# A change to a kernel

A Trainium2 kernel in raw Bass. Each change is traced through the code before it is run; then its result is given, and at the end why.

## The inputs

From the reference program:

~~~python
kernel_name = 'mk_hybrid_d2_jaxref_r8_256fc8'
~~~

The reference program's inputs, by name, type and shape:

~~~text
L0_attn_a_x: float32 [2, 1024, 128]
L0_attn_a_w_in: float32 [384, 128]
L0_attn_a_w_out: float32 [128, 128]
L0_attn_b_norm1_w: float32 [128]
L0_attn_b_norm2_w: float32 [128]
L0_attn_b_g_wq: float32 [128, 128]
L0_attn_b_g_kv_down: float32 [128, 32]
L0_attn_b_g_k_up: float32 [32, 32]
L0_attn_b_g_v_up: float32 [32, 32]
L0_attn_b_g_wo: float32 [128, 128]
L0_attn_b_l_wq: float32 [128, 128]
L0_attn_b_l_wk: float32 [128, 32]
L0_attn_b_l_wv: float32 [128, 32]
L0_attn_b_l_wo: float32 [128, 128]
L0_ffn_w_freq_real: float32 [128, 128]
L0_ffn_w_freq_imag: float32 [128, 128]
L0_ffn_bias: float32 [128]
L1_attn_a_W: float32 [128, 128]
L1_attn_a_b: float32 [128]
L1_attn_b_sf_w: float32 [128, 128]
L1_attn_b_sf_b: float32 [128]
L1_attn_b_mask: float32 [128, 128]
L1_attn_b_wq: float32 [128, 128]
L1_attn_b_bq: float32 [128]
L1_attn_b_wk: float32 [128, 128]
L1_attn_b_bk: float32 [128]
L1_attn_b_wv: float32 [128, 128]
L1_attn_b_bv: float32 [128]
L1_attn_b_wo: float32 [128, 128]
L1_attn_b_bo: float32 [128]
L1_attn_b_ff1_w: float32 [512, 128]
L1_attn_b_ff1_b: float32 [512]
L1_attn_b_ff2_w: float32 [128, 512]
L1_attn_b_ff2_b: float32 [128]
L1_attn_b_g1: float32 [128]
L1_attn_b_b1: float32 [128]
L1_attn_b_g2: float32 [128]
L1_attn_b_b2: float32 [128]
L1_attn_b_g3: float32 [128]
L1_attn_b_b3: float32 [128]
L1_ffn_input_ids: int32 [2, 64]
L1_ffn_gate_w: float32 [16, 128]
L1_ffn_gate_b: float32 [16]
L1_ffn_w13: float32 [16, 128, 128]
L1_ffn_w2: float32 [16, 128, 64]
L1_ffn_w13_s: float32 [128, 128]
L1_ffn_w2_s: float32 [128, 64]
~~~

## The kernel

This version passes the check below. Parts that the changes do not touch are left out, as marked.

~~~python
from contextlib import ExitStack
import numpy as np
import concourse.bass as bass
from concourse import mybir
F32 = mybir.dt.float32
BF16 = mybir.dt.bfloat16
BF16_NP = mybir.dt.np(BF16)
ALU = mybir.AluOpType
ACT = mybir.ActivationFunctionType
AX = mybir.AxisListType
B, S, E = 2, 1024, 128
T = B * S
CH = 512
NC = T // CH
CB = S // CH
P = 128
H, D = 16, E // 16
KVH = 4
G = 4
NG = H // G
KT = S // P
VW = 2 * D
ROWS = 9 * D
PAD = 64
SL = S + PAD
XROWS = 16
WIN_A, WIN_L = 64, 32
W_A, W_L = P + WIN_A, P + WIN_L
NEG = -1e30
SCALE = float(1.0 / np.sqrt(np.float32(D)))
NE, INTER, TOPK = 16, 64, 4
ROUTE = 2.5
NPAIR = NE // 2
FF = 4 * E
NORMS = 13
LANE = 20
AW, AG, AL, AR = 0, 1, 2, 3
GQA = (False, True, True, False)
ROPE = (False, True, True, False)
U_AW, U_F0, U_AG, U_AL, U_F1, U_LOC, U_M0, U_SF, U_AR, U_FF, U_M1 = range(11)
R_AW, R_AG, R_AL, R_LOC, R_AR = range(5)
RECIP_OF = {AW: R_AW, AG: R_AG, AL: R_AL, AR: R_AR}
WCOLS = [
# ... lines 44 to 51 left out
VCOLS = ["n1", "n2", "f_b", "loc_b", "sf_b", "r_bq", "r_bk", "r_bo", "ff1_b0", "ff1_b1", "ff1_b2", "ff1_b3",
         "ff2_b", "g1", "b1", "g2", "b2", "g3", "b3"]
CCOLS = [("dft_c", 128), ("dft_s", 128), ("dft_ns", 128), ("idft_c", 128), ("idft_ns", 128), ("ident", 128),
         ("center", 128), ("mean", 128), ("ones", 128), ("head_q", 128), ("head_k", 32), ("offdiag", 128),
         ("near", P * (2 * KT - 1))]
BCOLS = [("ident", 128), ("band_q", 2 * W_A), ("band_a", 2 * W_A), ("band_l", 2 * W_L), ("causal", 128),
         ("spread", NPAIR * 128)]
def columns(spec):
    at, out = 0, {}
    for name, n in spec:
        out[name] = (at, at + n)
        at += n
    return out, at
WAT, WN = columns(WCOLS)
CAT, CN = columns(CCOLS)
BAT, BN = columns(BCOLS)
VAT = {name: i for i, name in enumerate(VCOLS)}
def build(nc, xt, wp, vp, cp, bp, rope_q, rope_k, bias_q, bias_k, out):
    ctx = ExitStack()
    with ctx:
        def sb(name, shape, dt):
            return ctx.enter_context(nc.sbuf_tensor(name, shape, dt))
        def sem(name):
            return ctx.enter_context(nc.semaphore(name))
# ... lines 76 to 78 left out
        wsb = sb("wsb", [P, WN], F32)
        vsb = sb("vsb", [P, len(VCOLS)], F32)
        csb = sb("csb", [P, CN], F32)
        bsb = sb("bsb", [P, BN], BF16)
        eps = sb("eps", [P, 2], F32)
        fm = sb("fm", [P, 128], F32)
        g_kv = sb("g_kv", [P, 96], F32)
        ropeq = sb("ropeq", [P, 2, S], F32)
        ropek = sb("ropek", [KVH * D, 2, S], F32)
        nsq = sb("nsq", [P, NC, CH], F32)
        nrr = sb("nrr", [P, NC, CH], F32)
        vf = sb("vf", [P, B * KT, H, VW], F32)
        aux = sb("aux", [P, 6 * CH], F32)
        mxq = sb("mxq", [P, B, G * KT], F32)
        mxt = sb("mxt", [G * KT, B, 2, P], F32)
        mxp = sb("mxp", [G * KT, B, 3, P], BF16)
        stf = sb("stf", [P, B * G * (S + SL) // 2], F32)
        work = sb("work", [P, 16 * CH], F32)
        qst = stf[:, 0:B * G * S // 2].bitcast(BF16).rearrange("p (b g s) -> p b g s", b=B, g=G)
        kst = stf[:, B * G * S // 2:].bitcast(BF16).rearrange("p (b g s) -> p b g s", b=B, g=G)
        oev = aux[:, 0:4 * CH].rearrange("p (b s) -> p b s", b=B)
        vg = aux[:, 4 * CH:6 * CH].rearrange("p (b t g v) -> p b t g v", b=B, t=KT, g=G)
        prob = work[:].rearrange("p (s g w) -> p s g w", s=2, g=G)
        wbf = work[:, 0:12 * CH].bitcast(BF16).rearrange("p (t b i s) -> p t b i s", t=2, b=B, i=3)
        qf = work[:, 12 * CH:14 * CH].rearrange("p (m s) -> p m s", m=2)
        rem = work[:, 14 * CH:16 * CH].rearrange("p (m s) -> p m s", m=2)
        rope_t = aux[:].rearrange("p (m k s) -> p m k s", m=2, k=3)
        ot = stf[:, 0:T]
        dt_ = stf[:, T:2 * T]
        rcp = work[:, 0:12 * CH].rearrange("p (k c s) -> p k c s", k=3, c=NC)
        xtr = stf[:, 0:T]
        zr = stf[:, T:2 * T].rearrange("p (t d) -> p t d", t=B * KT)
        dacc = stf[:, 2 * T:3 * T]
        dloc = stf[:, 3 * T:4 * T]
        comb = stf[:, 0:T // 2].bitcast(BF16)
        moe = work[:, 0:12 * CH].rearrange("p (k m s) -> p k m s", k=6, m=2)
        rt = stf[:, T:T + 2048]
        ffh = work[:, 0:8 * CH].rearrange("p (m k s) -> p m k s", m=2, k=4)
        ps = ctx.enter_context(nc.psum_tensor("ps", [P, 8, CH], F32))
        def bank(i):
            return ps[:, i, :]
        def two(i):
            return ps[:, i:i + 2, :].rearrange("p a s -> p (a s)")
        def w_(name, rows=P):
            a, b = WAT[name]
            return wsb[0:rows, a:b]
        def c_(name, rows=P):
            a, b = CAT[name]
            return csb[0:rows, a:b]
        def b_(name):
            a, b = BAT[name]
            return bsb[:, a:b]
        def v_(name, rows=P):
            return vsb[0:rows, VAT[name]:VAT[name] + 1]
        def ch(t, c):
            return t[:, c * CH:(c + 1) * CH]
        scr_q = nc.dram_tensor("scr_q", (B, NG, 3, D, G * S), BF16, kind="Internal").ap()
        scr_k = nc.dram_tensor("scr_k", (B, NG, 3, D, G * SL), BF16, kind="Internal").ap()
        scr_kg = nc.dram_tensor("scr_kg", (B, KVH, 3, D, SL), BF16, kind="Internal").ap()
        scr_o = nc.dram_tensor("scr_o", (NG, P, T), F32, kind="Internal").ap()
# ... lines 139 to 147 left out
        n_sq = sem("norm_squared")
        n_var = sem("norm_variance")
        n_ln = sem("norm_log")
        n_r = sem("norm_factor")
        n_half = sem("norm_scaled")
        n_z = sem("norm_done")
        s_lin = sem("layer_out")
        s_res = sem("residual_done")
        s_mid = sem("residual_mid")
        p_mm = sem("proj_in_psum")
        p_t = sem("rope_products")
        p_rot = sem("rope_sum")
        p_sq = sem("head_squares")
        p_var = sem("head_variance")
        p_ln = sem("head_log")
        p_r = sem("head_factor")
        p_f = sem("proj_float")
        p_fn = sem("proj_normed")
        p_1 = sem("part_1")
        p_r1 = sem("rest_1")
        p_2 = sem("part_2")
        p_3 = sem("part_3")
        p_v = sem("values_in_psum")
        p_vf = sem("values_copied")
        s_pad = sem("key_padding_stored")
        s_scr = [sem(f"parts_stored{b}") for b in range(B)]
        s_ol = [sem(f"attention_out_loaded{b}") for b in range(B)]
        d_add = sem("denominator_guarded")
        d_ln = sem("denominator_log")
        d_0 = sem("reciprocal_guess")
        d_u = sem("reciprocal_product")
        d_v = sem("reciprocal_done")
        d_o = sem("attention_normed")
        l_xt = sem("loc_transformed")
        l_xc = sem("loc_transformed_copied")
        l_tr = sem("loc_transposed")
        l_tc = sem("loc_transposed_copied")
        l_s = sem("loc_scores")
        l_w = sem("loc_weighted")
        l_th = sem("loc_tanh")
        l_e = sem("loc_exp")
        l_p = sem("loc_diagonal_cleared")
        l_acc = sem("loc_sum")
        l_pv = sem("loc_values")
        l_den = sem("loc_denominator")
        m_log = sem("route_logits")
        m_e = sem("route_exp")
        m_d = sem("route_step")
        m_t = sem("route_transposed")
        m_c = sem("route_part")
        m_cs = sem("route_stack")
        m_gu = sem("expert_gate_up")
        m_sg = sem("expert_silu")
        m_su = sem("expert_product")
        m_h = sem("expert_hidden")
# ... lines 203 to 206 left out
        A = []
        for a, tag in enumerate(("win", "glob", "loc", "relu")):
            A.append(dict(
                stack=[sem(f"{tag}_stack_loaded{b}") for b in range(B)],
                vg=[sem(f"{tag}_values_ready{b}") for b in range(B)],
                unit=[sem(f"{tag}_unit{i}") for i in range(3)],
                soft=[sem(f"{tag}_probs{i}") for i in range(3)],
                pv=[sem(f"{tag}_pv{i}") for i in range(2)],
                oev=[sem(f"{tag}_out_copied{b}") for b in range(B)],
                st=[sem(f"{tag}_out_stored{b}") for b in range(B)],
            ))
# ... lines 218 to 223 left out
        def nrm(n):
            return [
                (x, z, "ln", None, None, (s_x, None)),
                (x, z, "ln", None, None, (s_res, U_AW)),
# ... lines 228 to 239 left out
        N_OF = {AW: 0, AG: 3, AL: 4, AR: 10}
        def wait_source(eng, n, c):
            s, k = nrm(n)[5]
            eng.wait_ge(s, 16 * NC if k is None else 4 * k + c + 1)
        def outputs(u, c):
            return 4 * (u - (u > U_LOC)) + c + 1
        def pieces(step, g):
            if step < 4:
                return [(step, P * step, P * step, CH), (step, CH, CH, S)]
            if step == 4:
                return [(5, 5 * P, 0, 3 * P), (7, 7 * P, 3 * P, 4 * P), (4, 4 * P, CH, S)]
            return [(6, 6 * P, 2 * P * g, 2 * P * g + 2 * P)]
        STEPS = 6
        UNITS = 5 * G + 1
        @block.sync
        def _(sp):
# ... lines 256 to 263 left out
            def rope_load(i):
                sp.dma_start(ropeq[:], rope_q[i].rearrange("k p s -> p k s")).then_inc(s_rope, 16)
                sp.dma_start(ropek[:], rope_k[i].rearrange("k p s -> p k s")).then_inc(s_rope, 16)
            def store_parts(a, b):
                for i in range(3):
                    for t in range(2):
                        rows = KVH * D if t and GQA[a] else P
                        dst = scr_q if t == 0 else (scr_kg if GQA[a] else scr_k)
                        done = 8 * a + 2 * (CB * b + CB - 1) + t + 1
                        sp.wait_ge([p_1, p_2, p_3][i], done)
                        if dst is scr_kg:
                            to = dst[b, :, i].rearrange("g d s -> d g s")[:, :, PAD:SL]
                        else:
                            to = dst[b, :, i].rearrange("g d (h s) -> g (d h) s", h=G)
                            if t:
                                to = to[:, :, PAD:SL]
                        sp.dma_start(to, wbf[0:rows, t, b, i]).then_inc(s_scr[b], 16)
                sp.wait_ge(s_scr[b], 16 * 6 * (a + 1))
            def load_stacks(a, g, b):
                q = A[a]
                parts = scr_q[b, bass.ds(g, 1)].rearrange("g i d s -> (g i) d s")
                for i in range(3):
                    sp.dma_start(qst[3 * D * i:3 * D * (i + 1), b].rearrange("p h s -> p (h s)"),
                                 parts[i:i + 1].broadcast_to([3, D, G * S])).then_inc(q["stack"][b], 16)
                nh = 1 if GQA[a] else G
                parts = (scr_kg if GQA[a] else scr_k)[b, bass.ds(g, 1)].rearrange("g j d s -> g (j d) s")
                sp.dma_start(kst[0:ROWS, b, 0:nh, :].rearrange("p h s -> p (h s)"),
                             parts.broadcast_to([3, 3 * D, nh * SL])).then_inc(q["stack"][b], 16)
                if a == AW:
                    sp.dma_start(qst[ROWS:ROWS + XROWS, b], bias_q[:, bass.ds(G * g, G), :])\
                      .then_inc(q["stack"][b], 16)
                    sp.dma_start(kst[ROWS:ROWS + XROWS, b], bias_k[:, bass.ds(G * g, G), :])\
                      .then_inc(q["stack"][b], 16)
            def load_max(g, b):
                sp.wait_ge(w_n, 4 * (2 * g + b + 1))
                for i in range(3):
                    r = ROWS + XROWS - 3 + i
                    sp.dma_start(qst[r:r + 1, b].rearrange("p g s -> p (g s)"), mxp[:, b, i, :]).then_inc(w_l[b], 16)
            def store_out(a, g, b):
                q = A[a]
                sp.wait_ge(q["oev"][b], g + 2)
                sp.dma_start(scr_o[bass.ds(g, 1), :, b * S:(b + 1) * S].rearrange("g p s -> (g p) s"),
                             oev[:, b, :]).then_inc(q["st"][b], 16)
            def attention(a):
                q = A[a]
                for b in range(B):
                    sp.sem_inc(q["st"][b], 16)
                if a != AW:
                    sp.wait_ge(s_zero, a)
                for b in range(B):
                    store_parts(a, b)
                    load_stacks(a, 0, b)
                def body(g, last):
                    if a == AW:
                        load_max(g, 0)
                        load_max(g, 1)
                    for b in range(B):
                        store_out(a, g, b)
                        if not last:
                            if a in (AW, AL):
                                sp.wait_ge(q["unit"][1], 8 * g + 4 * b + 4)
                            else:
                                sp.wait_ge(q["unit"][2], 14 * g + 7 * b + 7)
                            load_stacks(a, g + 1, b)
                with sp.Fori(0, NG - 1) as g:
                    body(g, False)
                body(NG - 1, True)
                for b in range(B):
                    sp.wait_ge(q["st"][b], 16 * (NG + 1))
                    for k, t in enumerate((ot, dt_)):
                        src = scr_o.rearrange("g (q r) s -> (g q) r s", q=G)[:, k * D:(k + 1) * D, b * S:(b + 1) * S]
                        sp.dma_start(t[:, b * S:(b + 1) * S], src).then_inc(s_ol[b], 16)
            sp.wait_ge(s_set, 1)
            zeros = stf[0:B * NG * 3 * D // 2, 0:G * PAD].bitcast(BF16)
            sp.dma_start(scr_k.rearrange("b g i d (h s) -> (b g i d h) s", h=G)[:, 0:PAD], zeros).then_inc(s_pad, 16)
            sp.dma_start(scr_kg.rearrange("b g i d s -> (b g i d) s")[:, 0:PAD],
                         zeros[:, 0:2 * PAD]).then_inc(s_pad, 16)
            sp.wait_ge(s_pad, 32)
            attention(AW)
            rope_load(0)
            attention(AG)
            sp.wait_ge(p_t, 8)
            rope_load(1)
            attention(AL)
            attention(AR)
            for c in range(NC):
                sp.wait_ge(s_res, 4 * U_M1 + c + 1)
                sp.dma_start(out[:, c * CH:(c + 1) * CH], ch(x, c)).then_inc(s_out, 16)
            sp.wait_ge(s_out, 16 * NC)
        @block.gpsimd
        def _(pool):
            def rest_of(a):
                def third(m):
                    k = 8 * a + m
                    c, t = m // 2, m % 2
                    r = KVH * D if t and GQA[a] else P
                    pool.wait_ge(p_2, k + 1)
                    part = wbf[0:r, t, c // CB, :, (c % CB) * CH:(c % CB + 1) * CH]
                    nc.gpsimd.tensor_tensor(part[:, 2], rem[0:r, t], part[:, 1], ALU.subtract).then_inc(p_3, 1)
                for m in range(2 * NC + 1):
# ... lines 364 to 374 left out
            def group_values(a):
                q = A[a]
                pool.wait_ge(p_vf, 4 * (a + 1))
                pool.wait_ge(p_3, 8 * (a + 1))
                nvh, nh = (1, 1) if GQA[a] else (G, G)
                with pool.Fori(0, NG) as g:
                    for b in range(B):
                        pool.wait_ge(q["oev"][b], g + 1)
                        nc.gpsimd.tensor_copy(vg[:, b, :, 0:nh, :],
                                              vf[:, b * KT:(b + 1) * KT, bass.ds(nvh * g, nvh), :])\
                            .then_inc(q["vg"][b], 1)
            def reciprocal(i):
                for c in range(NC):
                    d = ch(dloc if i == R_LOC else dt_, c)
                    pool.wait_ge(d_0, 4 * i + c + 1)
                    nc.gpsimd.tensor_tensor(rcp[:, 1, c], d, rcp[:, 0, c], ALU.mult).then_inc(d_u, 1)
            def attention(a):
                if a != AW:
                    pool.wait_ge(s_res, 4 * {AG: U_AW, AL: U_AG, AR: U_M0}[a] + 4)
                    nc.gpsimd.memset(stf[64:P, :], 0.0).then_inc(s_zero, 1)
                    pool.wait_ge(s_zero, a)
                rest_of(a)
                group_values(a)
                reciprocal(RECIP_OF[a])
            pool.wait_ge(s_cst, 48)
            attention(AW)
            attention(AG)
            attention(AL)
            for v in range(B * KT):
                t = v % KT
                blk = work[:, (4 + v % 2) * S + t * P:(4 + v % 2) * S + (t + 1) * P]
                pool.wait_ge(l_e, v + 1)
                nc.gpsimd.tensor_tensor(blk, blk, c_("offdiag"), ALU.mult).then_inc(l_p, 1)
            reciprocal(R_LOC)
            attention(AR)
        @block.scalar
        def _(act):
            def norm(n):
                src, _, kind, _, _, _ = nrm(n)
                for c in range(NC):
                    i = 4 * n + c
                    if kind == "ln":
                        act.wait_ge(n_cen, i + 1 - 4 * (n > 3) - 4 * (n > 4))
                        nc.scalar.activation(nsq[:, c], bank(c), ACT.Square).then_inc(n_sq, 1)
                    else:
                        wait_source(act, n, c)
                        nc.scalar.activation(nsq[:, c], ch(src, c), ACT.Square).then_inc(n_sq, 1)
                e = eps[:, 0:1] if kind == "ln" else eps[:, 1:2]
                for c in range(NC):
                    i = 4 * n + c
                    act.wait_ge(n_var, i + 1)
                    nc.scalar.activation(nrr[:, c], bank(4 + c), ACT.Ln, bias=e).then_inc(n_ln, 1)
                    act.wait_ge(n_ln, i + 1)
                    nc.scalar.activation(nrr[:, c], nrr[:, c], ACT.Exp, scale=-0.5).then_inc(n_r, 1)
            def parts_of(a):
                def part(m, n):
                    c, t = m // 2, m % 2
                    r = KVH * D if t and GQA[a] else P
                    return wbf[0:r, t, c // CB, n, (c % CB) * CH:(c % CB + 1) * CH]
                def first(m):
                    t = m % 2
                    r = KVH * D if t and GQA[a] else P
                    if ROPE[a]:
                        act.wait_ge(p_fn, 8 * (a - 1) + m + 1)
                    else:
                        act.wait_ge(p_f, (8 if a == AR else 0) + m + 1)
                    nc.scalar.activation(part(m, 0), qf[0:r, t], ACT.Copy).then_inc(p_1, 1)
                def second(m):
                    t = m % 2
                    r = KVH * D if t and GQA[a] else P
                    act.wait_ge(p_r1, 8 * a + m + 1)
                    nc.scalar.activation(part(m, 1), rem[0:r, t], ACT.Copy).then_inc(p_2, 1)
# ... lines 447 to 469 left out
            def parts_are_stored(a):
                for b in range(B):
                    act.wait_ge(s_scr[b], 16 * 6 * (a + 1))
            def band_soft(a):
                q = A[a]
                w = W_A if a == AW else W_L
                parts_are_stored(a)
                for i in range(2):
                    act.sem_inc(q["soft"][i], 1)
                with act.Fori(0, NG) as g:
                    for b in range(B):
                        for st in range(2):
                            act.wait_ge(q["pv"][st], 2 * g + b + 1)
                            for g4 in range(G):
                                k = G * st + g4
                                act.wait_ge(q["unit"][k % 2], 8 * g + 4 * b + k // 2 + 1)
                                src = ps[:, 2 * (k % 2):2 * (k % 2) + 2, 0:2 * w]
                                dst = prob[:, st, g4].rearrange("p (a s) -> p a s", a=2)[:, :, 0:2 * w]
                                nc.scalar.activation(dst, src, ACT.Exp, scale=SCALE).then_inc(q["soft"][k % 2], 1)
            def full_soft(a):
                q = A[a]
                slots = (0, 2) if a == AR else (0, 1, 2)
                parts_are_stored(a)
                for i in slots:
                    act.sem_inc(q["soft"][i], 1)
                with act.Fori(0, NG) as g:
                    for b in range(B):
                        for st in range(STEPS):
                            act.wait_ge(q["pv"][st % 2], 6 * g + 3 * b + st // 2 + 1)
                            for g4 in range(G if st < 5 else 1):
                                k = G * st + g4
                                if k % 3 not in slots:
                                    continue
                                lo = P * st if st < 4 else 0
                                act.wait_ge(q["unit"][k % 3], 14 * g + 7 * b + k // 3 + 1)
                                nc.scalar.activation(prob[:, st % 2, g4, lo:S], two(2 * (k % 3))[:, lo:S],
                                                     ACT.Relu if a == AR else ACT.Exp, scale=SCALE)\
                                    .then_inc(q["soft"][k % 3], 1)
            def reciprocal(i):
                for c in range(NC):
                    k = 4 * i + c
                    d = ch(dloc if i == R_LOC else dt_, c)
                    if i == R_LOC:
                        act.wait_ge(d_add, c + 1)
                        act.wait_ge(l_pv, B * KT)
                    elif i == R_AR:
                        act.wait_ge(d_add, 4 + c + 1)
                    else:
                        act.wait_ge(s_ol[c // CB], 32 * (i + 1))
                    nc.scalar.activation(rcp[:, 2, c], d, ACT.Ln).then_inc(d_ln, 1)
                    act.wait_ge(d_ln, k + 1)
                    nc.scalar.activation(rcp[:, 0, c], rcp[:, 2, c], ACT.Exp, scale=-1.0).then_inc(d_0, 1)
            def moe_layer(i):
                act.wait_ge(m_log, i + 1)
                nc.scalar.activation(rt[:, 0:16 * NE], bank(7)[:, 0:16 * NE], ACT.Exp, scale=-1.0)\
                    .then_inc(m_e, 1)
                for c in range(NC):
                    for j in range(NPAIR + 1):
                        k = (i * NC + c) * (NPAIR + 1) + j
                        r = P if j < NPAIR else INTER
                        act.wait_ge(m_gu, k + 1)
                        if k >= 2:
                            act.wait_ge(m_su, k - 1)
                        nc.scalar.activation(moe[0:r, 0, k % 2], ps[0:r, k % 2, :], ACT.Silu).then_inc(m_sg, 1)
            LOG_EXP = "natural_log_exp_and_others"
            nc.scalar.preload_act_table_set(LOG_EXP)
            act.wait_ge(s_cst, 48)
            act.wait_ge(s_set, 3)
            norm(0)
            parts_of(AW)
            band_soft(AW)
            reciprocal(R_AW)
            norm(1)
            norm(2)
            norm(3)
            parts_of(AG)
            full_soft(AG)
            reciprocal(R_AG)
            norm(4)
            parts_of(AL)
            band_soft(AL)
            reciprocal(R_AL)
            norm(5)
# ... lines 553 to 566 left out
            nc.scalar.preload_act_table_set(LOG_EXP)
            reciprocal(R_LOC)
            norm(7)
            moe_layer(0)
# ... lines 571 to 573 left out
            norm(10)
            parts_of(AR)
            full_soft(AR)
            reciprocal(R_AR)
            norm(11)
# ... lines 579 to 589 left out
        def _(dve):
            nc.vector.memzero(stf[:]).then_inc(s_set, 1)
            nc.vector.memset(eps[:, 0:1], 1e-5).then_inc(s_set, 1)
            nc.vector.memset(eps[:, 1:2], 1e-6).then_inc(s_set, 1)
            nc.vector.memset(vf[:, :, :, D:VW], 1.0).then_inc(s_set, 1)
            nc.vector.memzero(ps[:, 6:8, :]).then_inc(s_set, 1)
            def norm(n):
                src, dst, kind, g, b, _ = nrm(n)
                for c in range(NC):
                    i = 4 * n + c
                    dve.wait_ge(n_r, i + 1)
                    if kind == "rms":
                        nc.vector.scalar_tensor_tensor(out=ch(dst, c), in0=ch(src, c), scalar=v_(g), in1=nrr[:, c],
                                                       op0=ALU.mult, op1=ALU.mult).then_inc(n_z, 1)
                    elif g is None:
                        nc.vector.tensor_tensor(ch(dst, c), bank(c), nrr[:, c], ALU.mult).then_inc(n_z, 1)
                    else:
                        nc.vector.scalar_tensor_tensor(out=ch(dst, c), in0=bank(c), scalar=v_(g), in1=nrr[:, c],
                                                       op0=ALU.mult, op1=ALU.mult).then_inc(n_half, 1)
                        dve.wait_ge(n_half, 4 * (n - 9) + c + 1)
                        nc.vector.tensor_scalar(ch(dst, c), ch(dst, c), v_(b), None, ALU.add).then_inc(n_z, 1)
            def residual(u, dst, c, bias=None, src=None):
                dve.wait_ge(s_lin, outputs(u, c))
                last = u in (U_AL, U_FF)
                if bias is None:
                    ins = nc.vector.tensor_tensor(ch(dst, c), bank(4 + c), ch(dst, c), ALU.add)
                else:
                    ins = nc.vector.scalar_tensor_tensor(out=ch(dst, c), in0=bank(4 + c), scalar=v_(bias),
                                                         in1=ch(dst, c), op0=ALU.add, op1=ALU.add)
                if not last:
                    ins.then_inc(s_res, 1)
                    return
                ins.then_inc(s_mid, 1)
                dve.wait_ge(s_mid, (4 if u == U_FF else 0) + c + 1)
                nc.vector.tensor_tensor(ch(x, c), ch(x, c), ch(h, c), ALU.add).then_inc(s_res, 1)
            def project(a):
                nvh = KVH if GQA[a] else H
                def rotary(m):
                    k, kr, c, t = 8 * a + m, 8 * a + m - 8, m // 2, m % 2
                    r = KVH * D if t else P
                    tab = ropek if t else ropeq
                    cols = slice((c % CB) * CH, (c % CB + 1) * CH)
                    rt_ = rope_t[0:r, t]
                    dve.wait_ge(p_mm, k + 1)
# ... lines 634 to 642 left out
                def float_copy(m):
                    c, t = m // 2, m % 2
                    dve.wait_ge(p_mm, 8 * a + m + 1)
                    if m >= 2:
                        dve.wait_ge(p_r1, 8 * a + m - 1)
                    if a == AR:
                        ins = nc.vector.tensor_scalar(qf[:, t], bank(c + 4 * t), v_("r_bk" if t else "r_bq"), None,
                                                      ALU.add)
                    else:
                        ins = nc.vector.tensor_copy(qf[:, t], bank(c + 4 * t))
                    ins.then_inc(p_f, 1)
                def rest(m):
                    k, c, t = 8 * a + m, m // 2, m % 2
                    r = KVH * D if t and GQA[a] else P
                    if not ROPE[a]:
                        dve.wait_ge(p_f, (8 if a == AR else 0) + m + 1)
                    dve.wait_ge(p_1, k + 1)
                    if m >= 2:
                        dve.wait_ge(p_2, k - 1)
                        dve.wait_ge(p_3, k - 1)
                    part = wbf[0:r, t, c // CB, 0, (c % CB) * CH:(c % CB + 1) * CH]
                    nc.vector.tensor_tensor(rem[0:r, t], qf[0:r, t], part, ALU.subtract).then_inc(p_r1, 1)
                def copy_values(c):
                    dve.wait_ge(p_v, 4 * a + c + 1)
                    dst = vf[:, 4 * c:4 * c + 4, 0:nvh, 0:D]
                    src = bank(6 + c % 2 if ROPE[a] else c)[:, 0:4 * nvh * D]\
                        .rearrange("p (t h d) -> p t h d", t=4, d=D)
                    if a == AR:
                        bv = w_("r_bv").rearrange("p (h d) -> p h d", d=D)
                        for tt in range(4):
                            ins = nc.vector.tensor_tensor(dst[:, tt], src[:, tt], bv, ALU.add)
                    else:
                        ins = nc.vector.tensor_copy(dst, src)
                    ins.then_inc(p_vf, 1)
                for m in range(2 * NC + 1):
# ... lines 678 to 683 left out
            def copy_out(a, g, b):
                q = A[a]
                dve.wait_ge(q["pv"][1], (2 * g + b + 2) if a in (AW, AL) else (6 * g + 3 * b + 4))
                dve.wait_ge(q["st"][b], 16 * g + 16)
                nc.vector.tensor_copy(oev[:, b, :], two(6)).then_inc(q["oev"][b], 1)
            def attention_loop(a):
                q = A[a]
                for b in range(B):
                    dve.sem_inc(q["oev"][b], 1)
                if a == AW:
                    for i in range(2):
                        dve.sem_inc(w_m[i], 1)
                if a == AR:
                    dve.sem_inc(q["soft"][1], 1)
                with dve.Fori(0, NG) as g:
                    if a == AW:
                        for b in range(B):
                            for k in range(16):
# ... lines 702 to 711 left out
                            nc.vector.tensor_copy(mxp[:, b, 0], mxt[:, b, 0]).then_inc(w_n, 1)
                            dve.wait_ge(w_n, n + 1)
                            nc.vector.tensor_tensor(mxt[:, b, 1], mxt[:, b, 0], mxp[:, b, 0], ALU.subtract)\
                                .then_inc(w_n, 1)
                            dve.wait_ge(w_n, n + 2)
                            nc.vector.tensor_copy(mxp[:, b, 1], mxt[:, b, 1]).then_inc(w_n, 1)
                            dve.wait_ge(w_n, n + 3)
                            nc.vector.tensor_tensor(mxp[:, b, 2], mxt[:, b, 1], mxp[:, b, 1], ALU.subtract)\
                                .then_inc(w_n, 1)
                    for b in range(B):
                        if a == AR:
                            for st in range(STEPS):
                                dve.wait_ge(q["pv"][st % 2], 6 * g + 3 * b + st // 2 + 1)
                                for g4 in range(G if st < 5 else 1):
                                    k = G * st + g4
                                    if k % 3 != 1:
                                        continue
                                    lo = P * st if st < 4 else 0
                                    dve.wait_ge(q["unit"][1], 14 * g + 7 * b + k // 3 + 1)
                                    nc.vector.tensor_scalar(prob[:, st % 2, g4, lo:S], two(2)[:, lo:S],
                                                            SCALE, 0.0, ALU.mult, ALU.max)\
                                        .then_inc(q["soft"][1], 1)
                        copy_out(a, g, b)
            def attention_end(a, u, dst, bias=None):
                i = RECIP_OF[a]
                for c in range(NC):
                    if a == AR:
                        dve.wait_ge(s_ol[c // CB], 32 * 4)
                        nc.vector.tensor_scalar(ch(dt_, c), ch(dt_, c), 1e-9, None, ALU.add).then_inc(d_add, 1)
                for c in range(NC):
                    k = 4 * i + c
                    dve.wait_ge(d_u, k + 1)
                    nc.vector.scalar_tensor_tensor(out=rcp[:, 2, c], in0=rcp[:, 1, c], scalar=-2.0,
                                                   in1=rcp[:, 0, c], op0=ALU.add, op1=ALU.mult).then_inc(d_v, 1)
                    dve.wait_ge(d_v, k + 1)
                    nc.vector.scalar_tensor_tensor(out=ch(ot, c), in0=ch(ot, c), scalar=-1.0,
                                                   in1=rcp[:, 2, c], op0=ALU.mult, op1=ALU.mult).then_inc(d_o, 1)
                for c in range(NC):
                    residual(u, dst, c, bias)
            def moe_layer(i):
                nt = T // P
                e, s_, sel, w8 = (rt[:, k * 256:(k + 1) * 256].rearrange("p (t e) -> p t e", t=nt) for k in range(4))
                bi = rt[:, 1024:1024 + nt * LANE].rearrange("p (t e) -> p t e", t=nt)
                rep = rt[:, 1344:1344 + nt * LANE].rearrange("p (t e) -> p t e", t=nt)
                top = rt[:, 1664:1664 + nt * 8].rearrange("p (t e) -> p t e", t=nt)
                tot = rt[:, 1792:1792 + nt]
                cw = rt[:, 0:256].rearrange("p (t e) -> p t e", t=nt)
                k0 = 12 * i
                step = [k0]
                def done(ins):
                    step[0] += 1
                    ins.then_inc(m_d, 1)
                def after():
                    dve.wait_ge(m_d, step[0])
                dve.wait_ge(m_e, i + 1)
                done(nc.vector.tensor_scalar(s_, e, 1.0, None, ALU.add))
                done(nc.vector.memset(bi[:, :, NE:LANE], NEG))
                after()
                done(nc.vector.reciprocal(s_, s_))
                after()
                done(nc.vector.tensor_tensor(bi[:, :, 0:NE], s_,
                                             w_("gate_b").unsqueeze(1).broadcast_to([P, nt, NE]), ALU.add))
                after()
# ... lines 775 to 795 left out
                assert step[0] == k0 + 12
                nc.vector.memzero(stf[:, 0:T // 2]).then_inc(m_cs, 1)
                for c in range(NC):
                    tmp = rt[0:NE, 512:1024]
                    p2 = stf[0:NE, T // 2:T // 2 + CH // 2].bitcast(BF16)
                    k = 4 * (4 * i + c)
                    dve.wait_ge(m_t, 4 * i + c + 1)
# ... lines 803 to 846 left out
            norm(0)
            project(AW)
            attention_loop(AW)
            attention_end(AW, U_AW, x)
            norm(1)
            for c in range(NC):
# ... lines 853 to 858 left out
            norm(4)
            project(AL)
            attention_loop(AL)
            attention_end(AL, U_AL, h)
            norm(5)
            for c in range(NC):
# ... lines 865 to 894 left out
            for c in range(NC):
                k = 4 * R_LOC + c
                dve.wait_ge(d_u, k + 1)
                nc.vector.scalar_tensor_tensor(out=rcp[:, 2, c], in0=rcp[:, 1, c], scalar=-2.0,
# ... lines 899 to 911 left out
            norm(10)
            project(AR)
            attention_loop(AR)
            attention_end(AR, U_AR, h, "r_bo")
            norm(11)
            for c in range(NC):
# ... lines 918 to 921 left out
        def _(pe):
            def mm(o, l, r, start=True, stop=True):
                return nc.tensor.matmul(o, l, r, start=start, stop=stop, skip_group_check=True)
            def norm(n):
                src, _, kind, _, _, _ = nrm(n)
                if kind == "ln":
                    for c in range(NC):
                        wait_source(pe, n, c)
                        mm(bank(c), c_("center"), ch(src, c)).then_inc(n_cen, 1)
                for c in range(NC):
                    pe.wait_ge(n_sq, 4 * n + c + 1)
                    mm(bank(4 + c), c_("mean"), nsq[:, c]).then_inc(n_var, 1)
            def project(a):
                n = N_OF[a]
                if a == AW:
                    wq, wk, wv = [(w_("a_wq"),)], [(w_("a_wk"),)], w_("a_wv")
                if a == AR:
                    wq, wk, wv = [(w_("r_wq"),)], [(w_("r_wk"),)], w_("r_wv")
                if a == AG:
                    wq, wk, wv = [(w_("g_wq"), w_("g_wqr"))], [(g_kv[:, 0:32], g_kv[:, 32:64])], g_kv[:, 64:96]
                if a == AL:
                    wq, wk, wv = [(w_("l_wq"), w_("l_wqr"))], [(w_("l_wk"), w_("l_wkr"))], w_("l_wv")
                r_v = KVH * D if GQA[a] else P
                def values_by_token(c):
                    if ROPE[a]:
                        if c < 2:
                            pe.wait_ge(n_z, 4 * n + 3 + c)
                        else:
                            pe.wait_ge(p_vf, 4 * a + c - 1)
                    else:
                        pe.wait_ge(p_f, (8 if a == AR else 0) + 2 * c + 1)
                    for tt in range(4):
                        ins = mm(bank(6 + c % 2 if ROPE[a] else c)[:, tt * r_v:(tt + 1) * r_v],
                                 z[:, (4 * c + tt) * P:(4 * c + tt + 1) * P], wv)
                    ins.then_inc(p_v, 1)
# ... lines 957 to 979 left out
            def start_loop(a):
                q = A[a]
                for s in q["pv"]:
                    pe.sem_inc(s, 1)
                pe.wait_ge(p_vf, 4 * (a + 1))
                pe.wait_ge(p_2, 8 * (a + 1))
            def band_loop(a):
                q = A[a]
                w = W_A if a == AW else W_L
                mask = b_("band_a") if a == AW else b_("band_l")
                start_loop(a)
                def maxima(g, b):
# ... lines 992 to 1018 left out
                def values(g, b, st):
# ... lines 1020 to 1022 left out
                    if st == 0:
                        pe.wait_ge(q["vg"][b], g + 1)
                        pe.wait_ge(q["oev"][1 - b], g + 1 + b)
                    for j in range(4):
                        t = 4 * st + j
# ... lines 1028 to 1030 left out
                        for lo, hi in cuts:
                            for g4 in range(G):
                                kg = 0 if GQA[a] else g4
                                ins = mm(two(6)[32 * g4:32 * g4 + VW, lo:hi], vg[:, b, t, kg, :],
                                         prob[:, st, g4].rearrange("p (a s) -> p a s", a=2)
                                         [:, j // 2, (j % 2) * w + lo - t * P:(j % 2) * w + hi - t * P],
                                         lo in (0, CH) and t in (0, 3), t == KT - 1)
                    ins.then_inc(q["pv"][st], 1)
                with pe.Fori(0, NG) as g:
                    if a == AW:
                        maxima(g, 0)
                        maxima(g, 1)
                    for b in range(B):
                        if a == AW:
                            pe.wait_ge(w_l[b], 48 * (g + 1))
                        else:
# ... lines 1047 to 1051 left out
            def full_loop(a):
# ... lines 1053 to 1068 left out
                def values(g, b, st):
# ... lines 1070 to 1072 left out
                    if st == 0:
                        pe.wait_ge(q["vg"][b], g + 1)
                        pe.wait_ge(q["oev"][1 - b], g + 1 + b)
                    for n in range(len(pieces(st, 0))):
                        for g4 in range(G):
# ... lines 1078 to 1080 left out
                            ins = mm(two(6)[32 * g4:32 * g4 + VW, q0:q0 + hi - lo], vg[:, b, t, kg, :],
                                     pb[:, lo:hi], t == 0, t == KT - 1)
                    ins.then_inc(q["pv"][st % 2], 1)
                with pe.Fori(0, NG) as g:
                    for b in range(B):
# ... lines 1086 to 1091 left out
            def attention_end(a, u, wo):
                i = RECIP_OF[a]
                for c in range(NC):
                    pe.wait_ge(d_o, 4 * i + c + 1)
                    mm(bank(4 + c), w_(wo), ch(ot, c)).then_inc(s_lin, 1)
            def linear(u, n, lhs):
                for c in range(NC):
                    pe.wait_ge(n_z, 4 * n + c + 1)
                    mm(bank(4 + c), lhs, ch(z, c)).then_inc(s_lin, 1)
# ... lines 1101 to 1127 left out
                def down(c, j):
                    k = (i * NC + c) * (NPAIR + 1) + j
                    r = P if j < NPAIR else INTER
                    if j < NPAIR:
                        pe.wait_ge(m_h, (i * NC + c) * NPAIR + j + 1)
                    else:
                        pe.wait_ge(m_su, k + 1)
                    return mm(bank(4 + c), w_("w_down", r)[:, j * P:j * P + P], moe[0:r, 2, k % 2], j == 0, j == NPAIR)
# ... lines 1136 to 1232 left out
def bf16_parts(v):
    out, rest = [], v.astype(np.float32)
    for _ in range(3):
        part = rest.astype(BF16_NP)
        out.append(part)
        rest = rest - part.astype(np.float32)
    return out
def float_constants():
    c = np.zeros((P, CN), np.float32)
    def put(name, v):
        a, b = CAT[name]
        c[0:v.shape[0], a:b] = v
# ... lines 1245 to 1264 left out
def bfloat_constants():
    c = np.zeros((P, BN), np.float32)
    def put(name, v):
        a, b = BAT[name]
        c[0:v.shape[0], a:b] = v
# ... lines 1270 to 1273 left out
    put("band_q", np.tile(np.where(ok, 0.0, NEG), (1, 2)))
    ok = (w - i >= 0) & (w - i <= WIN_A)
    put("band_a", np.tile(np.where(ok, 0.0, NEG), (1, 2)))
    w = np.arange(W_L)[None, :]
    ok = (w - i >= 0) & (w - i < WIN_L)
    put("band_l", np.tile(np.where(ok, 0.0, NEG), (1, 2)))
# ... lines 1280 to 1319 left out
def kernel(**inputs):
# ... lines 1321 to 1328 left out
    def put(name, a):
        lo, hi = WAT[name]
        w[0:a.shape[0], lo:hi] = a
# ... lines 1332 to 1386 left out
    args = [nc.dram_tensor(n, a.shape, mybir.dt.from_np(a.dtype), kind="ExternalInput").ap()
            for n, a in arrays.items()]
    args.append(nc.dram_tensor("out_x", (E, T), F32, kind="ExternalOutput").ap())
# ... lines 1390 to 1393 left out
~~~

## The check

Each version is built for the chip and then run in the instruction-level simulator with its race detector on. The run must end, and the outputs must be finite and agree with the reference within bounds. A version can fail by a data race, a semaphore race, a deadlock, NaN or inf, wrong values, a read of memory that it has not written, or a refusal by the build. The simulator fills memory that was never written with NaN and refuses most reads of bytes that still belong to an earlier tile.

## Change 1, to the kernel above

~~~diff
--- before.py
+++ after.py
@@ -103,8 +103,8 @@
         qf = work[:, 12 * CH:14 * CH].rearrange("p (m s) -> p m s", m=2)
         rem = work[:, 14 * CH:16 * CH].rearrange("p (m s) -> p m s", m=2)
         rope_t = aux[:].rearrange("p (m k s) -> p m k s", m=2, k=3)
-        ot = stf[:, 0:T]
-        dt_ = stf[:, T:2 * T]
+        ot = nsq[:].rearrange("p c s -> p (c s)")
+        dt_ = nrr[:].rearrange("p c s -> p (c s)")
         rcp = work[:, 0:12 * CH].rearrange("p (k c s) -> p k c s", k=3, c=NC)
         xtr = stf[:, 0:T]
         zr = stf[:, T:2 * T].rearrange("p (t d) -> p t d", t=B * KT)
@@ -172,6 +172,7 @@
         s_pad = sem("key_padding_stored")
         s_scr = [sem(f"parts_stored{b}") for b in range(B)]
         s_ol = [sem(f"attention_out_loaded{b}") for b in range(B)]
+        s_dl = [sem(f"denominator_loaded{b}") for b in range(B)]
         d_add = sem("denominator_guarded")
         d_ln = sem("denominator_log")
         d_0 = sem("reciprocal_guess")
@@ -299,9 +300,17 @@
                 for i in range(3):
                     r = ROWS + XROWS - 3 + i
                     sp.dma_start(qst[r:r + 1, b].rearrange("p g s -> p (g s)"), mxp[:, b, i, :]).then_inc(w_l[b], 16)
-            def store_out(a, g, b):
+            def store_out(a, g, b, last):
                 q = A[a]
                 sp.wait_ge(q["oev"][b], g + 2)
+                if last:
+                    for k, t in ((1, dt_), (0, ot)):
+                        for g4 in range(G):
+                            to = D * (G * g + g4)
+                            sp.dma_start(t[to:to + D, b * S:(b + 1) * S],
+                                         oev[32 * g4 + k * D:32 * g4 + (k + 1) * D, b, :])\
+                              .then_inc((s_ol if k == 0 else s_dl)[b], 16)
+                    return
                 sp.dma_start(scr_o[bass.ds(g, 1), :, b * S:(b + 1) * S].rearrange("g p s -> (g p) s"),
                              oev[:, b, :]).then_inc(q["st"][b], 16)
             def attention(a):
@@ -318,7 +327,7 @@
                         load_max(g, 0)
                         load_max(g, 1)
                     for b in range(B):
-                        store_out(a, g, b)
+                        store_out(a, g, b, last)
                         if not last:
                             if a in (AW, AL):
                                 sp.wait_ge(q["unit"][1], 8 * g + 4 * b + 4)
@@ -327,12 +336,14 @@
                             load_stacks(a, g + 1, b)
                 with sp.Fori(0, NG - 1) as g:
                     body(g, False)
+                for b in range(B):
+                    sp.wait_ge(q["st"][b], 16 * NG)
+                    for k, t in ((1, dt_), (0, ot)):
+                        src = scr_o[0:NG - 1].rearrange("g (q r) s -> (g q) r s", q=G)
+                        sp.dma_start(t[0:G * D * (NG - 1), b * S:(b + 1) * S],
+                                     src[:, k * D:(k + 1) * D, b * S:(b + 1) * S])\
+                          .then_inc((s_ol if k == 0 else s_dl)[b], 16)
                 body(NG - 1, True)
-                for b in range(B):
-                    sp.wait_ge(q["st"][b], 16 * (NG + 1))
-                    for k, t in enumerate((ot, dt_)):
-                        src = scr_o.rearrange("g (q r) s -> (g q) r s", q=G)[:, k * D:(k + 1) * D, b * S:(b + 1) * S]
-                        sp.dma_start(t[:, b * S:(b + 1) * S], src).then_inc(s_ol[b], 16)
             sp.wait_ge(s_set, 1)
             zeros = stf[0:B * NG * 3 * D // 2, 0:G * PAD].bitcast(BF16)
             sp.dma_start(scr_k.rearrange("b g i d (h s) -> (b g i d h) s", h=G)[:, 0:PAD], zeros).then_inc(s_pad, 16)
@@ -506,6 +517,9 @@
                                                      ACT.Relu if a == AR else ACT.Exp, scale=SCALE)\
                                     .then_inc(q["soft"][k % 3], 1)
             def reciprocal(i):
+                if i != R_LOC:
+                    a = {r: a for a, r in RECIP_OF.items()}[i]
+                    act.wait_ge(A[a]["pv"][1], (2 if a in (AW, AL) else 6) * NG + 1)
                 for c in range(NC):
                     k = 4 * i + c
                     d = ch(dloc if i == R_LOC else dt_, c)
@@ -515,7 +529,7 @@
                     elif i == R_AR:
                         act.wait_ge(d_add, 4 + c + 1)
                     else:
-                        act.wait_ge(s_ol[c // CB], 32 * (i + 1))
+                        act.wait_ge(s_dl[c // CB], 80 * (i + 1))
                     nc.scalar.activation(rcp[:, 2, c], d, ACT.Ln).then_inc(d_ln, 1)
                     act.wait_ge(d_ln, k + 1)
                     nc.scalar.activation(rcp[:, 0, c], rcp[:, 2, c], ACT.Exp, scale=-1.0).then_inc(d_0, 1)
@@ -736,7 +750,7 @@
                 i = RECIP_OF[a]
                 for c in range(NC):
                     if a == AR:
-                        dve.wait_ge(s_ol[c // CB], 32 * 4)
+                        dve.wait_ge(s_dl[c // CB], 80 * (AR + 1))
                         nc.vector.tensor_scalar(ch(dt_, c), ch(dt_, c), 1e-9, None, ALU.add).then_inc(d_add, 1)
                 for c in range(NC):
                     k = 4 * i + c
@@ -744,6 +758,7 @@
                     nc.vector.scalar_tensor_tensor(out=rcp[:, 2, c], in0=rcp[:, 1, c], scalar=-2.0,
                                                    in1=rcp[:, 0, c], op0=ALU.add, op1=ALU.mult).then_inc(d_v, 1)
                     dve.wait_ge(d_v, k + 1)
+                    dve.wait_ge(s_ol[c // CB], 80 * (a + 1))
                     nc.vector.scalar_tensor_tensor(out=ch(ot, c), in0=ch(ot, c), scalar=-1.0,
                                                    in1=rcp[:, 2, c], op0=ALU.mult, op1=ALU.mult).then_inc(d_o, 1)
                 for c in range(NC):
~~~

### Trace

1. Hunks in order.
   - `ot` and `dt_` move from `stf[:, 0:T]` and `stf[:, T:2*T]` to flat views of `nsq` and `nrr`.
   - Two semaphores `s_dl[b]` are added.
   - `store_out` takes `last`. When it is set, eight SBUF-to-SBUF DMAs (4 heads, k = 1 and 0) go from `oev` into `dt_`/`ot`, raising `s_dl`/`s_ol`, and `scr_o` and `st` are left alone.
   - `body` passes `last`.
   - The `scr_o` load moves between the `Fori` and `body(NG - 1, True)`. It covers groups 0..2 and waits `st >= 16*NG`.
   - ScalarE `reciprocal` gains a wait on `pv[1]`, and its load wait becomes `s_dl >= 80*(i+1)`.
   - VectorE `attention_end` waits `s_dl >= 80*(AR+1)` in the AR case, and `s_ol >= 80*(a+1)` before the `ot` product.

2. Shapes. `nsq` and `nrr` are `[P, NC, CH]` = [128, 4, 512], so `p (c s)` gives [128, 2048] = T in F32. `ch(ot, c)` is then exactly `nsq[:, c]`. Both tensors are F32 SBUF, legal for ScalarE, VectorE, GpSimd and the PE moving operand. No space is added.

3. Row mapping. For `scr_o[0:3]` with q=4, r=32 the view is (12, 32, T). The slice `k*D:(k+1)*D` gives (12, 8, 1024), 96 rows, into `t[0:96, ...]`. Row (4g+q)*8+r lands at that partition. The last group writes `to = 8*(12+g4)` = 96, 104, 112, 120, eight rows each, from `oev[32*g4 + 8k : +8]`. Same rule, rows 96..127, with no overlap and no gap. k=1 goes to `dt_` and k=0 to `ot`, as the old `enumerate((ot, dt_))` did. Both ends of the new DMAs are SBUF with partitions in dim 0 only.

4. Store counts. `sem_inc(st, 16)` plus stores at g=0,1,2 gives 64. The moved wait is `16*NG` = 64. Does anything printed need the former 80? `copy_out` waits `16*g+16`: g=0 needs 16, g=2 needs 48, g=3 needs 64. All are met. The only other printed wait, `16*(NG+1)`, is removed. No printed wait asks for a missing increment.

5. Can the moved load deadlock? SP waits `st >= 64` before `load_max(3, b)` in AW. `st` = 64 needs only the g=2 stores to finish, and SP issued those inside the loop after `oev[b] >= 4`. That rests on g=2 work on PE and VectorE, whose stacks and maxima were already loaded. Nothing of g=3 is needed. VectorE g=3 `copy_out` also needs only 64. Closed.

6. Load counts. Per attention and b, `s_dl[b]` gets 1 load and 4 copies, 5*16 = 80, and `s_ol[b]` likewise. Thresholds: AW 80, AG 160, AL 240 through `i+1` (R_AW, R_AG, R_AL = 0, 1, 2) and AR 320 through `AR+1` = 4. The Trainium skill (DMA page) warns that DMAs in flight sharing one semaphore can meet a partial count with mixed completions. Here each threshold is the full sum of everything issued so far. Can the next attention's increments join early? Its loads follow `store_parts`, which waits `p_1` to `p_3`. ScalarE issues the first two parts after this reciprocal and GpSimd the third behind `p_2`, all resting on VectorE work after `attention_end`. The increments are ordered behind the waits.

7. Probabilities against `rcp`. `rcp` is `work[:, 0:12*CH]` and `prob` is all of `work`. The new `s_dl[0]` can be full while b=1 is still being multiplied. Does ScalarE then overwrite `prob`? The new wait is `pv[1] >= 2*NG+1` = 9 for bands. `start_loop` gives 1, and each of the 8 (g, b) pairs adds 1 at st=1, so 9 means the last. Full loops: 1 + 3*8 = 25, and `6*NG+1` = 25, with st=5 the last odd step. Matmuls complete in program order, so st=4 reads are done as well. GpSimd writes `rcp` after `d_0` and VectorE after `d_u`, both behind that. Closed by the new wait, which is needed and has the right count.

8. Earlier norm uses of `nsq`/`nrr` against the DMA writes. PE reads `nsq` before `n_var`, and ScalarE and VectorE use `nrr` before `n_z`. Projections read `z` after `n_z`, and SP reaches the moved load only after `p_1..p_3` for all chunks and three groups of attention. The norm reads are over. Some projection lines are left out, but `float_copy`, `rest` and `copy_values` show the dependence on `p_mm` and `p_v`.

9. Later norm writes against `ot`/`dt_` reads. Suspicion: does ScalarE `norm(1)` overwrite `nsq` while PE still reads `ot`? Its Square of chunk c waits `n_cen`, which PE raises after `s_res` 4*U_AW+c+1. That `s_res` comes from `residual`, which waits `s_lin` from `mm(bank(4 + c), w_(wo), ch(ot, c))`. So the same chunk is read first. For an rms norm such as the one feeding AL, ScalarE itself runs `wait_source`. The full `nrm` table is left out, but a source waiting on the preceding residual closes chunk by chunk in the same way. `dt_` chunk c is read by ScalarE Ln and GpSimd before `d_u`, hence before `d_v`, `d_o`, `s_lin`, `s_res`, and then before `nrr[:, c]` is rewritten. Chunk c of `ot` is the same bytes as `nsq[:, c]` (step 2), so no neighbouring chunk is at risk.

10. `oev` reuse. The final copies read `oev`, and later `rope_t` or another `copy_out` overwrites `aux`. VectorE waits `s_ol[0]` and `s_ol[1]` at full count. The `s_dl` readers are covered through ScalarE, `d_0`, `d_u`, or directly in AR. Both halves are finished before VectorE leaves `attention_end`. Inside the last group, b=0 and b=1 are separate halves of `oev`.

11. PSUM. PE `attention_end` writes banks 4..7. Banks 6 and 7 were read by `copy_out`. Bank 6 is c=2, whose `d_o` follows `s_ol[1]` at full count; those DMAs followed `oev[1] >= 5`, raised by the last copy, and the b=0 copy is earlier on the FIFO. Banks 4 and 5 were read in the full loops by ScalarE probabilities, each needed by PE before the last `pv`, and in AW by VectorE, before its `d_o`. Ordered.

12. AR. VectorE adds 1e-9 to `dt_` in place after `s_dl` = 320, ScalarE waits `d_add >= 4+c+1`, and GpSimd waits `d_0`. `attention_end(AR)` also waits `s_ol` = 320 before touching `ot`. In `reciprocal`, `RECIP_OF` inverts to AR for i=4, and R_LOC skips the new wait and uses `dloc`, still in `stf`.

13. DRAM. The next attention's first `scr_o` store follows its `oev`, which lies behind VectorE's `s_ol` and ScalarE's `s_dl` waits, so the old reads have landed. Groups 0..2 are read after `st` = 64, with all stores complete. Slot 3 of `scr_o` is no longer written or read.

14. `stf` no longer holds `ot`/`dt_`. The pool memset of `stf[64:P]` still waits the preceding `s_res`, and PE's stack reads precede that. Later writers of `xtr`, `rt` and `comb` do not depend on the old contents in printed lines.

15. Weighing. Counts, shapes and row maps agree, and no fault is found. The riskiest new access is ScalarE's write of `rcp` over `prob` once b=0's denominators are in; `act.wait_ge(A[a]["pv"][1], ...)` closes it. Next is the norm aliasing, closed by the `s_lin` to `s_res` chain. Remaining doubt sits in left-out lines that might use `nsq`, `nrr`, `ot` or `st`. The forecast is a pass.

Verdict before the run: it passes the check (chance of passing: 87 in 100).

### Result

The version passed the check.

## Why change 1 passed

A near version failed with a data race:

~~~text
RaceCondition: Single-core race (core 0)
READ(work) without proper synchronization with prior op WRITE(work) which is Activation instruction #93, but this READ is only synchronized with Activation instructions through #92.
Prior Instruction I-1099 : ACT Activation wait:S[denominator_loaded0]>=80 out=[dt.float32@work_set+4096:[[8192, 128], [1, 512]]] in=[dt.float32@nrr_set:[[2048, 128], [1, 512]], 0, 1, 0] func=ActivationFunctionType.Ln  update:S[denominator_log]++1
[cut]
~~~

From that version to this one:

~~~diff
--- before.py
+++ after.py
@@ -518,4 +518,7 @@
                                     .then_inc(q["soft"][k % 3], 1)
             def reciprocal(i):
+                if i != R_LOC:
+                    a = {r: a for a, r in RECIP_OF.items()}[i]
+                    act.wait_ge(A[a]["pv"][1], (2 if a in (AW, AL) else 6) * NG + 1)
                 for c in range(NC):
                     k = 4 * i + c
~~~

The tightest spot is `rcp`, which is `work[:, 0:12 * CH]`, while `prob` is all of `work`.

This change gives each batch its own denominator semaphore. `s_dl[0]` reaches 80 from one load and four copies for b=0 alone, while PE may still multiply b=1 of the last group by `prob`. ScalarE has already issued its last Exp, but PE's reads remain.

`act.wait_ge(A[a]["pv"][1], (2 if a in (AW, AL) else 6) * NG + 1)` keeps them ordered. For the band loops it asks for 9, the initial 1 plus 8 (g, b) pairs. For the full loops it asks for 25, 1 + 3*8. Both are raised by the last `values` matmul that raises `pv[1]`. The Trainium skill's tensor engine page has matmuls completing in program order.

The near version lacks exactly this wait. Its message names I-1099, an Ln waiting `S[denominator_loaded0]>=80` and writing at `work_set+4096`. That is `rcp[:, 2, 0]`, the same floats as the start of `prob[:, 1, 0]`. The unordered READ is not named; likely it is PE's st=1 matmul of b=1.

In the earlier passing kernel the loads followed `store_out` for both batches, hence both `oev` waits. The deciding rule, that one engine's write needs a wait covering another engine's earlier reads of its bytes, comes from the message and the code.

The trace in hindsight. The forecast was right. Step 7 decided it: it asked whether ScalarE overwrites `prob` while b=1 is multiplied, and closed this with the `pv[1]` wait, 9 and 25, which recount correctly. The near run confirms that this wait is needed. Steps 8 and 9 rested partly on left-out lines of `project` and `nrm`, and step 14 on unprinted users of `stf`. The pass settles those doubts for the simulator; a chip run was not run.

To carry over. When per-batch loads that were issued only after every batch's output are issued as soon as their own batch's output is ready, check every scratch buffer written after the earlier batch's wait for readers still working on the later batch, and count the wait that covers the last of them.
